# A change to a kernel

A Trainium2 kernel in Tile for eight cores. Each change is traced through the code before it is run; then its result is given, and at the end why.

## The inputs

From the reference program:

~~~python
kernel_name = 'mk_adj_resnorm_d1_adj_r2_eda5fe'
~~~

The reference program's inputs, by name, type and shape, before any split over the cores:

~~~text
x: bfloat16 [64, 128, 512]
adj: bfloat16 [64, 128, 128]
L0_gnn_n2e_q_w: bfloat16 [512, 512]
L0_gnn_n2e_q_b: bfloat16 [512]
L0_gnn_n2e_k_w: bfloat16 [512, 512]
L0_gnn_n2e_k_b: bfloat16 [512]
L0_gnn_n2e_v_w: bfloat16 [512, 512]
L0_gnn_n2e_v_b: bfloat16 [512]
L0_gnn_e2n_q_w: bfloat16 [512, 512]
L0_gnn_e2n_q_b: bfloat16 [512]
L0_gnn_e2n_k_w: bfloat16 [512, 512]
L0_gnn_e2n_k_b: bfloat16 [512]
L0_gnn_e2n_v_w: bfloat16 [512, 512]
L0_gnn_e2n_v_b: bfloat16 [512]
L0_gnn_norm1_g: bfloat16 [512]
L0_gnn_norm1_b: bfloat16 [512]
L0_gnn_norm2_g: bfloat16 [512]
L0_gnn_norm2_b: bfloat16 [512]
L0_gnn_norm3_g: bfloat16 [512]
L0_gnn_norm3_b: bfloat16 [512]
L0_gnn_ffn_w1: bfloat16 [2048, 512]
L0_gnn_ffn_b1: bfloat16 [2048]
L0_gnn_ffn_w2: bfloat16 [512, 2048]
L0_gnn_ffn_b2: bfloat16 [512]
~~~

## The kernel

This version passes the check below.

~~~python
from concourse import mybir
import concourse.bass as bass
import concourse.replica_groups as rg
from concourse.libnrt import PhysicalAddress
from concourse.masks import make_identity
BF = mybir.dt.bfloat16
F32 = mybir.dt.float32
ACT = mybir.ActivationFunctionType
OP = mybir.AluOpType
AX = mybir.AxisListType
ADD_MIN = None
NG = 8
P = 128
D = 512
H = 8
EPS = 1e-5
NEG = -1e30
def input_shard_spec():
    ax = ("core_a", "core_b", "hbm")
    return {"x": (ax, None, None), "adj": (ax, None, None)}
def kernel(tc, ins, outs):
    nc = tc.nc
    out = outs[0][:]
    W = {k[len("L0_gnn_"):]: v[:] for k, v in ins.items() if k.startswith("L0_gnn_")}
    x, adj = ins["x"][:], ins["adj"][:]
    import contextlib
    es = contextlib.ExitStack()
    with es:
        const = es.enter_context(tc.sbuf_pool(name="const", bufs=1))
        wp = es.enter_context(tc.sbuf_pool(name="wp", bufs=1))
        act = es.enter_context(tc.sbuf_pool(name="act", bufs=2))
        att = es.enter_context(tc.sbuf_pool(name="att", bufs=2))
        sml = es.enter_context(tc.sbuf_pool(name="sml", bufs=4))
        ps_s = es.enter_context(tc.psum_pool(name="ps_s", bufs=4))
        ps_t = es.enter_context(tc.psum_pool(name="ps_t", bufs=2))
        ps_m = es.enter_context(tc.psum_pool(name="ps_m", bufs=2))
        dram = es.enter_context(tc.tile_pool(name="dram", bufs=1, space=bass.MemoryType.DRAM))
        idb = const.tile([P, P], BF, name="idb")
        make_identity(nc, idb[:])
        warm = const.tile([P, 1], F32, name="warm")
        nc.vector.memset(warm[:], 0.0)
        wz = const.tile([P, D], BF, name="wz")
        nc.vector.memset(wz[:], 0.0)
        ones = const.tile([P, 1], BF, name="ones")
        nc.vector.memset(ones[:], 1.0)
        epst = const.tile([P, 1], F32, name="epst")
        nc.vector.memset(epst[:], EPS)
        mhalf = const.tile([P, 1], F32, name="mhalf")
        nc.gpsimd.memset(mhalf[:], -0.5)
        xn = const.tile([P, NG, D], BF, name="xn")
        xr = x.rearrange("g p f -> p g f")
        rowsA = ["n2e_q_b", "n2e_k_b"]
        rowsB = ["e2n_q_b", "e2n_k_b", "norm1_g", "norm1_b", "norm2_g", "norm2_b", "ffn_b1"]
        NA, NR = 8, 4 * 6 + 16 + 8
        NB = NR - NA
        vrowA = const.tile([NA, P], BF, name="vrowA")
        vrowB = att.tile([P, 4, P], BF, name="vrowB", tag="bb", bufs=1)[0:NB, 0, :]
        col = {}
        def load_rows(names, t, r0, base, eng):
            for nme in names:
                n = W[nme].shape[0] // P
                eng.dma_start(out=t[r0 - base:r0 - base + n, :], in_=W[nme].rearrange("(c p) -> c p", p=P))
                col[nme] = r0
                r0 += n
        bcn = ["n2e_v_b", "e2n_v_b", "norm2_g", "norm2_b", "ffn_b2", "norm3_g", "norm3_b"]
        bc = {nme: const.tile([P, D], BF, name="bc_" + nme) for nme in bcn}
        def load_bc(nme, eng):
            eng.dma_start(out=bc[nme][:], in_=W[nme].unsqueeze(0).to_broadcast([P, D]))
        xT = [const.tile([P, 4, D], BF, name=f"xT{h}") for h in range(2)]
        wT = {}
        for nme in ["n2e_q_w", "n2e_k_w", "n2e_v_w"]:
            wT[nme] = wp.tile([P, 4, D], BF, name="T_" + nme)
        wE = wp.tile([P, 4, 3, D], BF, name="wE")
        w1T = wp.tile([P, 4, 2048], BF, name="w1T")
        w2T = wp.tile([P, 16, D], BF, name="w2T")
        def load_T(dst, src):
            nc.sync.dma_start_transpose(out=dst, in_=src)
        def load_E(k, nme):
            load_T(wE[:, :, k, :], W[nme])
        def load_w1(j):
            load_T(w1T[:, :, j * 256:j * 256 + 256], W["ffn_w1"][j * 256:j * 256 + 256, :])
        def load_w2(j):
            load_T(w2T[:, j * 4:j * 4 + 4, :], W["ffn_w2"][:, j * 512:j * 512 + 512])
        xrows = x.rearrange("g p f -> (g p) f")
        load_rows(rowsA, vrowA, 0, 0, nc.scalar)
        load_rows(rowsB, vrowB, NA, NA, nc.gpsimd)
        adn = const.tile([P, NG, P], BF, name="adn")
        load_T(xT[0][:, :, 0:256], xrows[0:256, :])
        load_T(wT["n2e_q_w"][:], W["n2e_q_w"])
        load_T(wT["n2e_k_w"][:], W["n2e_k_w"])
        ar = adj.rearrange("g p f -> p g f")
        nc.scalar.dma_start(out=adn[:, 0:2, :], in_=ar[:, 0:2, :])
        load_bc("n2e_v_b", nc.sync)
        load_T(wT["n2e_v_w"][:], W["n2e_v_w"])
        load_T(xT[0][:, :, 256:512], xrows[256:512, :])
        nc.sync.dma_start(out=adn[:, 2:8, :], in_=ar[:, 2:8, :])
        PE, DVE, SCA, POOL, SP = (mybir.EngineType.PE, mybir.EngineType.DVE, mybir.EngineType.Activation, mybir.EngineType.Pool,
                                  mybir.EngineType.SP)
        vcol = const.tile([P, NR], F32, name="vcol")
        vcolb = const.tile([P, NR], BF, name="vcolb")
        def do_vcol(vrow, r0, n):
            pt = ps_t.tile([P, 8, P], BF, name="tp", tag="tp")
            nc.tensor.transpose(pt[:, 0, 0:n], vrow, idb[0:n, 0:n])
            nc.vector.tensor_copy(vcol[:, r0:r0 + n], pt[:, 0, 0:n])
            nc.vector.tensor_copy(vcolb[:, r0:r0 + n], pt[:, 0, 0:n])
        def vc(nme, c):
            k = col[nme] + c
            return vcol[:, k:k + 1]
        def w1_lhs(ic, f):
            return w1T[:, ic, f * P:f * P + P]
        def w2_rhs(f):
            return w2T[:, f, :]
        def k2_lhs(ic, oc):
            return wE[:, ic, 0, oc * P:oc * P + P]
        def v2_rhs(ic):
            return wE[:, ic, 1, :]
        def q2_lhs(ic, oc):
            return wE[:, ic, 2, oc * P:oc * P + P]
        def n2e_lhs(nme):
            return lambda ic, oc: wT[nme][:, ic, oc * P:(oc + 1) * P]
        mB = const.tile([P, NG, P], BF, name="mB")
        mBT = const.tile([P, NG, P], BF, name="mBT")
        r3 = const.tile([P, NG, D], BF, name="r3")
        k2b = const.tile([P, 4], F32, name="k2b")
        v2b = const.tile([P, D], F32, name="v2b")
        cb2 = const.tile([P, D], BF, name="cb2")
        qT = [act.tile([P, 4, D], BF, name="qT", tag="qT") for h in range(2)]
        kT = [act.tile([P, 4, D], BF, name="kT", tag="kT") for h in range(2)]
        q2T = [act.tile([P, 4, D], BF, name="q2T", tag="q2T") for h in range(2)]
        k2T = [act.tile([P, 4, D], BF, name="k2T", tag="k2T") for h in range(2)]
        n1T = [act.tile([P, 4, D], BF, name="n1T", tag="n1T") for h in range(2)]
        n2T = [act.tile([P, 4, D], BF, name="n2T", tag="n2T") for h in range(2)]
        def do_masks(lo, hi):
            nc.vector.tensor_scalar(out=mB[:, lo:hi, :], in0=adn[:, lo:hi, :], scalar1=0.0, scalar2=NEG, op0=OP.is_le, op1=OP.mult)
            pt = ps_t.tile([P, NG, P], BF, name="tp", tag="tp")
            for g in range(lo, hi):
                nc.tensor.transpose(pt[:, g, :], mB[:, g, :], idb[:])
            nc.vector.tensor_copy(mBT[:, lo:hi, :], pt[:, lo:hi, :])
        def proj_units(dst, wt, src, bias, pr):
            ts = slice(pr * 256, pr * 256 + 256)
            def one(o2):
                pm = ps_m.tile([P, 2, 256], F32, name="mm", tag="mm")
                for k in range(2):
                    for ic in range(4):
                        nc.tensor.matmul(pm[:, k, :], lhsT=wt(ic, o2 * 2 + k), rhs=src[:, ic, ts],
                                         start=(ic == 0), stop=(ic == 3))
                for k in range(2):
                    nc.scalar.activation(dst[:, o2 * 2 + k, ts], pm[:, k, :], ACT.Identity, bias=bias(o2 * 2 + k))
            return [lambda o2=o2: one(o2) for o2 in range(2)]
        def e2n_bias():
            b0 = col["norm1_b"]
            bb = att.tile([P, 4, P], BF, name="bb", tag="bb", bufs=1)
            nc.gpsimd.tensor_copy(out=bb[:], in_=vcolb[:, b0:b0 + 4].unsqueeze(2).to_broadcast([P, 4, P]))
            def keys():
                pm = ps_m.tile([P, D], F32, name="mm", tag="mm")
                for oc in range(4):
                    for ic in range(4):
                        nc.tensor.matmul(pm[:, oc:oc + 1], lhsT=k2_lhs(ic, oc), rhs=vcolb[:, b0 + ic:b0 + ic + 1],
                                         start=(ic == 0), stop=(ic == 3))
                kb = col["e2n_k_b"]
                nc.vector.tensor_tensor(out=k2b[:], in0=pm[:, 0:4], in1=vcol[:, kb:kb + 4], op=OP.add)
            def values():
                pm = ps_m.tile([P, D], F32, name="mm", tag="mm")
                for ic in range(4):
                    nc.tensor.matmul(pm[:], lhsT=bb[:, ic, :], rhs=v2_rhs(ic), start=(ic == 0), stop=(ic == 3))
                nc.vector.tensor_tensor(out=v2b[:], in0=pm[:], in1=bc["e2n_v_b"][:], op=OP.add)
            return [keys, values]
        def e2n_gain(ic):
            kv = wE[:, ic, 0:2, :]
            nc.vector.tensor_scalar(out=kv, in0=kv, scalar1=vc("norm1_g", ic), scalar2=None, op0=OP.mult)
        def n2_affine(hf, lo, hi, eng):
            for c in range(4):
                t = n2T[hf][:, c, lo * P:hi * P]
                eng.tensor_scalar(out=t, in0=t, scalar1=vc("norm2_g", c), scalar2=vc("norm2_b", c), op0=OP.mult, op1=OP.add)
        class Att:
            def __init__(self, kind, g):
                self.kind, self.g = kind, g
                self.hf, self.gi = divmod(g, 4)
                self.ts = slice(self.gi * P, (self.gi + 1) * P)
                if kind == 1:
                    self.q, self.k, self.mask, self.wv, self.src = qT[self.hf], kT[self.hf], mBT, (lambda ic: wT["n2e_v_w"][:, ic, :]), xT[self.hf]
                else:
                    self.q, self.k, self.mask, self.wv, self.src = q2T[self.hf], k2T[self.hf], mB, v2_rhs, n1T[self.hf]
            def scores(self):
                self.sc = [ps_s.tile([P, 4, P], F32, name="sc", tag="sc") for _ in range(2)]
                self.nmx = sml.tile([P, H], F32, name="nmx", tag="nmx")
                for a in range(2):
                    r = slice(64 * a, 64 * a + 64)
                    for c in range(4):
                        nc.tensor.matmul(self.sc[a][:, c, :], lhsT=self.q[r, c, self.ts], rhs=self.k[r, c, self.ts],
                                         start=True, stop=True)
            def maskmax(self, lo, hi):
                for c in range(lo, hi):
                    for a in range(2):
                        h = 2 * c + a
                        nc.vector.tensor_tensor_reduce(out=self.sc[a][:, c, :], in0=self.sc[a][:, c, :],
                                                       in1=self.mask[:, self.g, :], scale=-0.125, scalar=3e38,
                                                       op0=OP.add, op1=OP.min, accum_out=self.nmx[:, h:h + 1])
            def vproj(self, pool, tag):
                self.v = att.tile([P, D], BF, name="v", tag="v", bufs=3)
                self.pv = pm = pool.tile([P, D], F32, name="pv", tag=tag)
                for ic in range(4):
                    nc.tensor.matmul(pm[:], lhsT=self.src[:, ic, self.ts], rhs=self.wv(ic),
                                     start=(ic == 0), stop=(ic == 3))
                vb = bc["n2e_v_b"] if self.kind == 1 else v2b
                nc.vector.tensor_tensor(out=self.v[:], in0=pm[:], in1=vb[:], op=OP.add)
            def exp(self, a):
                if a == 0:
                    self.w = att.tile([P, 2, 4, P], BF, name="w", tag="w")
                for c in range(4):
                    h = 2 * c + a
                    nc.scalar.activation(self.w[:, a, c, :], self.sc[a][:, c, :], ACT.Exp, bias=self.nmx[:, h:h + 1],
                                         scale=-1.0)
            def wtrans(self):
                self.wt = att.tile([P, 2, 4, P], BF, name="wt", tag="wt")
                nc.sync.dma_start_transpose(out=self.wt[:].rearrange("p a c f -> p (a c) f"),
                                            in_=self.w[:].rearrange("p a c f -> p (a c f)"))
            def sums(self, pv):
                if pv is None:
                    pv = ps_t.tile([P, D], F32, name="pv", tag="tp")
                for h in range(H):
                    nc.tensor.matmul(pv[:, h:h + 1], lhsT=self.wt[:, h % 2, h // 2, :], rhs=ones[:], start=True, stop=True)
                self.smp = pv
            def recip(self):
                self.rs = sml.tile([P, H], F32, name="rs", tag="rs")
                nc.vector.reciprocal(self.rs[:], self.smp[:, 0:H])
            def av(self, pool, tag):
                self.pav = pool.tile([P, H, 64], F32, name="av", tag=tag)
                for h in range(H):
                    nc.tensor.matmul(self.pav[:, h, :], lhsT=self.wt[:, h % 2, h // 2, :],
                                     rhs=self.v[:, h * 64:(h + 1) * 64], start=True, stop=True)
            def zmul(self):
                self.z = att.tile([P, D], BF, name="z", tag="z")
                nc.vector.tensor_tensor(out=self.z[:].rearrange("p (h d) -> p h d", h=H), in0=self.pav[:],
                                        in1=self.rs[:].unsqueeze(2).to_broadcast([P, H, 64]), op=OP.mult)
            def resid(self):
                nc.gpsimd.tensor_tensor(out=self.z[:], in0=self.z[:], in1=xn[:, self.g, :], op=OP.add)
            def bn_stats(self):
                self.st = sml.tile([P, 6], F32, name="st", tag="st")
                nc.vector.bn_stats(self.st[:], self.z[:])
            def bn_aggr(self):
                self.mv = sml.tile([P, 2], F32, name="mv", tag="mv")
                self.rstd = sml.tile([P, 1], F32, name="rstd", tag="rstd")
                nc.vector.bn_aggr(self.mv[:], self.st[:])
                nc.gpsimd.tensor_scalar(out=self.rstd[:], in0=self.mv[:, 1:2], scalar1=EPS, scalar2=None, op0=OP.add)
                nc.gpsimd.tensor_tensor(out=self.rstd[:], in0=self.rstd[:], in1=mhalf[:], op=OP.pow)
            def apply(self):
                self.n = att.tile([P, D], BF, name="n1", tag="n1")
                nc.vector.tensor_scalar(out=self.n[:], in0=self.z[:], scalar1=self.mv[:, 0:1], scalar2=self.rstd[:],
                                        op0=OP.subtract, op1=OP.mult)
            def to_T(self):
                dst = (n1T if self.kind == 1 else n2T)[self.hf][:, :, self.ts]
                nc.sync.dma_start_transpose(out=dst, in_=self.n[:])
            def mk_r3(self, bias):
                if self.kind == 2:
                    nc.gpsimd.tensor_tensor(out=r3[:, self.g, :], in0=self.n[:], in1=bc["norm2_g"][:], op=OP.mult)
                    if bias:
                        res_b(self.g)
        def res_b(g):
            nc.gpsimd.tensor_tensor(out=r3[:, g, :], in0=r3[:, g, :], in1=cb2[:], op=OP.add)
        def ln_stats_act(z, mv, rstd):
            st = sml.tile([P, 6], F32, name="st", tag="st")
            nc.vector.bn_stats(st[:], z)
            nc.vector.bn_aggr(mv[:], st[:])
            sd = sml.tile([P, 1], F32, name="sd", tag="sd")
            nc.scalar.activation(sd[:], mv[:, 1:2], ACT.Sqrt, bias=epst[:])
            return sd
        def ln_stats(z, mv, rstd):
            st = sml.tile([P, 6], F32, name="st", tag="st")
            nc.vector.bn_stats(st[:], z)
            nc.vector.bn_aggr(mv[:], st[:])
            nc.gpsimd.tensor_scalar(out=rstd[:], in0=mv[:, 1:2], scalar1=EPS, scalar2=None, op0=OP.add)
            nc.gpsimd.tensor_tensor(out=rstd[:], in0=rstd[:], in1=mhalf[:], op=OP.pow)
        def ln(z, dst):
            mv = sml.tile([P, 2], F32, name="mv", tag="mv")
            rstd = sml.tile([P, 1], F32, name="rstd", tag="rstd")
            ln_stats(z, mv, rstd)
            nc.vector.tensor_scalar(out=dst, in0=z, scalar1=mv[:, 0:1], scalar2=rstd[:], op0=OP.subtract, op1=OP.mult)
        def run(units):
            for u in units:
                u()
        fq = []
        def fill(n):
            for _ in range(n):
                if fq:
                    fq.pop(0)()
        order = [(1, g) for g in range(NG)] + [(2, g) for g in range(NG)]
        jobs = [Att(k, g) for k, g in order]
        def J(i):
            return jobs[i] if 0 <= i < len(jobs) else None
        hTs = [None, None]
        def ffn1_units(hf, parts):
            hTs[hf] = act.tile([P, 16, D], BF, name="hT", tag="hT", bufs=1)
            def one(f, lo, hi):
                ts = slice(lo * P, hi * P)
                pool, tag = ((ps_m, "mm"), (ps_t, "tp"))[(f // 4 + hf) % 2]
                pm = pool.tile([P, 2, 256], F32, name="mf", tag=tag)[:, :, 0:(hi - lo) * P]
                for k in range(2):
                    for ic in range(4):
                        nc.tensor.matmul(pm[:, k, :], lhsT=w1_lhs(ic, f + k), rhs=n2T[hf][:, ic, ts],
                                         start=(ic == 0), stop=(ic == 3))
                for k in range(2):
                    nc.scalar.activation(hTs[hf][:, f + k, ts], pm[:, k, :], ACT.Gelu, bias=vc("ffn_b1", f + k))
            return [lambda f=f, lo=lo, hi=hi: one(f, lo, hi) for lo, hi in parts for f in range(0, 16, 2)]
        zf = [None] * NG
        def ffn2_units(g, pool, tag, ident):
            hf, gi = divmod(g, 4)
            st = {}
            def piece(q):
                if q == 0:
                    st["pm"] = pool.tile([P, D], F32, name="y", tag=tag)
                    if ident:
                        nc.tensor.matmul(st["pm"][:], lhsT=idb[:], rhs=r3[:, g, :], start=True, stop=False)
                for f in range(q * 4, q * 4 + 4):
                    nc.tensor.matmul(st["pm"][:], lhsT=hTs[hf][:, f, gi * P:(gi + 1) * P], rhs=w2_rhs(f),
                                     start=(f == 0 and not ident), stop=(f == 15))
                if q == 3 and ident:
                    zf[g] = st["pm"]
                elif q == 3:
                    zf[g] = att.tile([P, D], F32, name="zf", tag="zf", bufs=4)
                    nc.vector.tensor_tensor(out=zf[g][:], in0=st["pm"][:], in1=r3[:, g, :], op=OP.add)
            return [lambda q=q: piece(q) for q in range(4)]
        def slot(t, f1=1, f2=1):
            a, b, c, d = J(t), J(t - 1), J(t - 2), J(t - 3)
            pool, tag = ps_t, "tp"
            if a:
                a.scores()
            if b:
                b.exp(0)
                b.exp(1)
                b.wtrans()
            if a:
                a.maskmax(0, 2)
            if a:
                a.vproj(pool, tag)
            if d:
                d.bn_stats()
            fill(f1)
            if c:
                c.sums(a.pv if a else None)
                c.av(pool, tag)
            if a:
                a.maskmax(2, 3)
            if d:
                d.bn_aggr()
            if c:
                c.recip()
            if a:
                a.maskmax(3, 4)
            if c:
                c.zmul()
                c.resid()
            if d:
                d.apply()
                d.to_T()
                d.mk_r3(t >= 15)
            fill(f2)
        def xb(g):
            nc.vector.tensor_tensor(out=xn[:, g, :], in0=xn[:, g, :], in1=bc["norm3_b"][:], op=OP.add)
        def groups(g):
            cc = cch[0]
            return [(1, 8, cc.sems[g])] if g < NG - 1 else [(1, 4, cc.sems[g]), (4, 8, cc.sems[NG])]
        class Fin:
            def __init__(self, g):
                self.g = g
            def s1(self):
                g = self.g
                self.mv = sml.tile([P, 2], F32, name="mv", tag="mv")
                self.rstd = sml.tile([P, 1], F32, name="rstd", tag="rstd")
                if g < 7:
                    ln_stats(zf[g][:], self.mv, self.rstd)
                else:
                    self.sd = ln_stats_act(zf[g][:], self.mv, self.rstd)
            def s2(self):
                g = self.g
                n3 = att.tile([P, D], BF, name="n3", tag="n1")
                nc.vector.scalar_tensor_tensor(out=n3[:], in0=zf[g][:], scalar=self.mv[:, 0:1], in1=bc["norm3_g"][:],
                                               op0=OP.subtract, op1=OP.mult)
                if g >= 7:
                    nc.vector.reciprocal(self.rstd[:], self.sd[:])
                self.t = att.tile([P, D], BF, name="t", tag="t")
                nc.vector.scalar_tensor_tensor(out=self.t[:], in0=n3[:], scalar=self.rstd[:], in1=xn[:, g, :],
                                               op0=OP.mult, op1=OP.add)
                self.mv2 = sml.tile([P, 2], F32, name="mv2", tag="mv2")
                self.rstd2 = sml.tile([P, 1], F32, name="rstd2", tag="rstd2")
                if g < 7:
                    ln_stats(self.t[:], self.mv2, self.rstd2)
                else:
                    self.sd2 = ln_stats_act(self.t[:], self.mv2, self.rstd2)
            def s3(self):
                if self.g >= 7:
                    nc.vector.reciprocal(self.rstd2[:], self.sd2[:])
                nc.vector.tensor_scalar(out=r3[:, self.g, :], in0=self.t[:], scalar1=self.mv2[:, 0:1],
                                        scalar2=self.rstd2[:], op0=OP.subtract, op1=OP.mult)
            def s4(self):
                g = self.g
                y = r3[:, g, :]
                cc = cch[0]
                for arm in tc.SwitchCoreId([mybir.EngineType.Pool, mybir.EngineType.SP], n=128):
                    lg = arm.logical
                    r = lg % 8
                    base = lg - r
                    root = PhysicalAddress.from_phys(rg.logical_to_physical_core_id(base, arm.node_id_4), node_id=arm.node_id_4)
                    if r == 0:
                        nc.sync.dma_start(out=out[g], in_=y)
                        if g == 0:
                            cc.wait_entry_barrier(synchronizes=[recv[g][:]])
                        dst = out.rearrange("(r g) p f -> r g p f", g=NG)
                        for lo, hi, sem in groups(g):
                            tot = 0
                            for k in range(lo, hi):
                                ph = rg.logical_to_physical_core_id(base + k, arm.node_id_4)
                                tot += bin(rg.get_dma_mask_from_physical(ph, root.phys)).count("1")
                            cc.wait_inc(sem, tot, acquire=[recv[g][lo - 1:hi - 1]])
                            nc.sync.dma_start(out=dst[lo:hi, g], in_=recv[g][lo - 1:hi - 1])
                    else:
                        cc.remote_dma(recv[g][r - 1], y, remote_sem=[sem for lo, hi, sem in groups(g) if lo <= r < hi][0], pid=root.pnc, routing_id=root.rid,
                                      dma_engine_mask=rg.get_dma_mask_from_physical(arm.pa.phys, root.phys))
        recv = [dram.tile([7, P, D], BF, name=f"recv{g}") for g in range(NG)]
        cch = []
        with tc.manual_schedule(engines={PE, DVE, SCA, POOL, SP}):
            def qk(p):
                h, pr = divmod(p, 2)
                return (proj_units(qT[h], n2e_lhs("n2e_q_w"), xT[h], lambda c: vc("n2e_q_b", c), pr)
                        + proj_units(kT[h], n2e_lhs("n2e_k_w"), xT[h], lambda c: vc("n2e_k_b", c), pr))
            def qk2(p):
                h, pr = divmod(p, 2)
                return (proj_units(q2T[h], q2_lhs, xT[h], lambda c: vc("e2n_q_b", c), pr)
                        + proj_units(k2T[h], k2_lhs, n1T[h], lambda c: k2b[:, c:c + 1], pr))
            nc.scalar.activation(warm[:], warm[:], ACT.Exp)
            pw = ps_s.tile([P, D], F32, name="pw", tag="sc")
            for _ in range(8):
                nc.tensor.matmul(pw[:], lhsT=wz[:, 0:P], rhs=wz[:], start=True, stop=True)
            do_vcol(vrowA[:], 0, NA)
            u = qk(0)
            run(u[:2])
            do_masks(0, 2)
            run(u[2:])
            fq += qk(1)
            load_T(xT[1][:], xrows[512:1024, :])
            nc.sync.dma_start(out=xn[:, 0:4, :], in_=xr[:, 0:4, :])
            slot(0)
            do_masks(2, NG)
            do_vcol(vrowB, NA, NB)
            load_E(0, "e2n_k_w")
            load_bc("e2n_v_b", nc.sync)
            slot(1)
            fq += qk(2)
            load_E(1, "e2n_v_w")
            slot(2)
            load_E(2, "e2n_q_w")
            nc.sync.dma_start(out=xn[:, 4:8, :], in_=xr[:, 4:8, :])
            slot(3)
            fq += e2n_bias() + qk(3) + qk2(0)
            load_w1(0)
            slot(4, 1, 2)
            e2n_gain(0)
            e2n_gain(1)
            load_w1(1)
            slot(5, 2, 2)
            e2n_gain(2)
            e2n_gain(3)
            for p in range(4):
                if p < 3:
                    fq += qk2(p + 1)
                load_bc(bcn[2 + p], nc.sync)
                if p < 3:
                    load_w1(2 + 2 * p)
                slot(6 + 2 * p)
                if p == 3:
                    n2_affine(0, 0, 1, nc.gpsimd)
                if p == 2:
                    nc.gpsimd.tensor_tensor(out=cb2[:], in0=bc["norm2_b"][:], in1=bc["ffn_b2"][:], op=OP.add)
                if p < 3:
                    load_w1(3 + 2 * p)
                else:
                    load_bc(bcn[6], nc.sync)
                slot(7 + 2 * p)
            n2_affine(0, 1, 2, nc.gpsimd)
            u = ffn1_units(0, ((0, 2), (2, 4)))
            fq += u
            slot(14, 2, 0)
            for j in range(4):
                load_w2(j)
            fill(4)
            n2_affine(0, 2, 4, nc.vector)
            fill(10)
            for g in range(4):
                xb(g)
                res_b(g)
                fq += ffn2_units(g, ps_m, "mm", False)
            fin = [Fin(g) for g in range(NG)]
            slot(15, 2, 1)
            slot(16, 4, 0)
            fin[0].s1()
            slot(17, 4, 0)
            fin[0].s2()
            fin[1].s1()
            n2_affine(1, 0, 2, nc.vector)
            slot(18, 5, 0)
            fin[0].s3()
            fin[1].s2()
        with tc.collective(replica_groups=[list(range(8))], shared_outs=[r[:] for r in recv], sems=NG + 1) as cc, \
                tc.manual_schedule(engines={PE, DVE, SCA, POOL, SP}):
            cch.append(cc)
            fin[0].s4()
            hu = ffn1_units(1, ((0, 2), (2, 3), (3, 4)))
            run(hu[:2])
            fin[2].s1()
            n2_affine(1, 2, 4, nc.vector)
            fin[1].s3()
            fin[1].s4()
            fin[2].s2()
            fin[3].s1()
            run(hu[2:4])
            fin[2].s3()
            fin[2].s4()
            fin[3].s2()
            run(hu[4:6])
            fin[3].s3()
            fin[3].s4()
            for g in range(4, NG):
                xb(g)
            run(hu[6:16])
            for g in range(4, NG):
                if g == 7:
                    run(hu[16:])
                run(ffn2_units(g, ps_s, "sc", True))
                fin[g].s1()
                fin[g].s2()
                fin[g].s3()
                fin[g].s4()
~~~

## The check

Each version is built for the chip and then run in the instruction-level simulator with its race detector on. The run must end, and the outputs must be finite and agree with the reference within bounds. A version can fail by a data race, a semaphore race, a deadlock, NaN or inf, wrong values, a read of memory that it has not written, or a refusal by the build. The simulator fills memory that was never written with NaN and refuses most reads of bytes that still belong to an earlier tile. Tile gives a tile its slot at its first write; tiles of one tag take their slots in the order in which the code first writes them, while other ready work may be reordered; a deadlock over slots is found when the kernel is built.

## Change 1, to the kernel above

~~~diff
--- before.py
+++ after.py
@@ -43,6 +43,8 @@
         nc.vector.memset(wz[:], 0.0)
         ones = const.tile([P, 1], BF, name="ones")
         nc.vector.memset(ones[:], 1.0)
+        mone = const.tile([P, H], F32, name="mone")
+        nc.gpsimd.memset(mone[:], -1.0)
         epst = const.tile([P, 1], F32, name="epst")
         nc.vector.memset(epst[:], EPS)
         mhalf = const.tile([P, 1], F32, name="mhalf")
@@ -175,6 +177,7 @@
         class Att:
             def __init__(self, kind, g):
                 self.kind, self.g = kind, g
+                self.nacc = 6 if 3 <= (kind - 1) * NG + g < 13 else H
                 self.hf, self.gi = divmod(g, 4)
                 self.ts = slice(self.gi * P, (self.gi + 1) * P)
                 if kind == 1:
@@ -183,6 +186,8 @@
                     self.q, self.k, self.mask, self.wv, self.src = q2T[self.hf], k2T[self.hf], mB, v2_rhs, n1T[self.hf]
             def scores(self):
                 self.sc = [ps_s.tile([P, 4, P], F32, name="sc", tag="sc") for _ in range(2)]
+                self.sm = sml.tile([P, H], F32, name="sm", tag="sm")
+                self.rs = sml.tile([P, H], F32, name="rs", tag="rs")
                 self.nmx = sml.tile([P, H], F32, name="nmx", tag="nmx")
                 for a in range(2):
                     r = slice(64 * a, 64 * a + 64)
@@ -210,20 +215,27 @@
                 for c in range(4):
                     h = 2 * c + a
                     nc.scalar.activation(self.w[:, a, c, :], self.sc[a][:, c, :], ACT.Exp, bias=self.nmx[:, h:h + 1],
-                                         scale=-1.0)
+                                         scale=-1.0, **({"accum_out": self.sm[:, h:h + 1]} if h < self.nacc else {}))
             def wtrans(self):
                 self.wt = att.tile([P, 2, 4, P], BF, name="wt", tag="wt")
                 nc.sync.dma_start_transpose(out=self.wt[:].rearrange("p a c f -> p (a c) f"),
                                             in_=self.w[:].rearrange("p a c f -> p (a c f)"))
             def sums(self, pv):
-                if pv is None:
-                    pv = ps_t.tile([P, D], F32, name="pv", tag="tp")
-                for h in range(H):
+                if self.nacc == H:
+                    return
+                for h in range(self.nacc, H):
                     nc.tensor.matmul(pv[:, h:h + 1], lhsT=self.wt[:, h % 2, h // 2, :], rhs=ones[:], start=True, stop=True)
                 self.smp = pv
+            def recip_acc(self):
+                if self.nacc == H:
+                    nc.vector.reciprocal(self.rs[:], self.sm[:])
+                else:
+                    k = self.nacc
+                    nc.gpsimd.tensor_tensor(out=self.rs[:, 0:k], in0=self.sm[:, 0:k], in1=mone[:, 0:k], op=OP.pow)
             def recip(self):
-                self.rs = sml.tile([P, H], F32, name="rs", tag="rs")
-                nc.vector.reciprocal(self.rs[:], self.smp[:, 0:H])
+                k = self.nacc
+                if k < H:
+                    nc.vector.reciprocal(self.rs[:, k:H], self.smp[:, k:H])
             def av(self, pool, tag):
                 self.pav = pool.tile([P, H, 64], F32, name="av", tag=tag)
                 for h in range(H):
@@ -293,15 +305,17 @@
             hTs[hf] = act.tile([P, 16, D], BF, name="hT", tag="hT", bufs=1)
             def one(f, lo, hi):
                 ts = slice(lo * P, hi * P)
-                pool, tag = ((ps_m, "mm"), (ps_t, "tp"))[(f // 4 + hf) % 2]
-                pm = pool.tile([P, 2, 256], F32, name="mf", tag=tag)[:, :, 0:(hi - lo) * P]
-                for k in range(2):
+                w = (hi - lo) * P
+                n = D // w
+                pool, tag = ((ps_m, "mm"), (ps_t, "tp"))[(f // (2 * n) + hf) % 2]
+                pm = pool.tile([P, n, w], F32, name="mf", tag=tag)
+                for k in range(n):
                     for ic in range(4):
                         nc.tensor.matmul(pm[:, k, :], lhsT=w1_lhs(ic, f + k), rhs=n2T[hf][:, ic, ts],
                                          start=(ic == 0), stop=(ic == 3))
-                for k in range(2):
+                for k in range(n):
                     nc.scalar.activation(hTs[hf][:, f + k, ts], pm[:, k, :], ACT.Gelu, bias=vc("ffn_b1", f + k))
-            return [lambda f=f, lo=lo, hi=hi: one(f, lo, hi) for lo, hi in parts for f in range(0, 16, 2)]
+            return [lambda f=f, lo=lo, hi=hi: one(f, lo, hi) for lo, hi in parts for f in range(0, 16, 4 // (hi - lo))]
         zf = [None] * NG
         def ffn2_units(g, pool, tag, ident):
             hf, gi = divmod(g, 4)
@@ -354,6 +368,8 @@
                 d.apply()
                 d.to_T()
                 d.mk_r3(t >= 15)
+            if b:
+                b.recip_acc()
             fill(f2)
         def xb(g):
             nc.vector.tensor_tensor(out=xn[:, g, :], in0=xn[:, g, :], in1=bc["norm3_b"][:], op=OP.add)
@@ -467,8 +483,6 @@
                 if p < 3:
                     load_w1(2 + 2 * p)
                 slot(6 + 2 * p)
-                if p == 3:
-                    n2_affine(0, 0, 1, nc.gpsimd)
                 if p == 2:
                     nc.gpsimd.tensor_tensor(out=cb2[:], in0=bc["norm2_b"][:], in1=bc["ffn_b2"][:], op=OP.add)
                 if p < 3:
@@ -476,15 +490,17 @@
                 else:
                     load_bc(bcn[6], nc.sync)
                 slot(7 + 2 * p)
-            n2_affine(0, 1, 2, nc.gpsimd)
-            u = ffn1_units(0, ((0, 2), (2, 4)))
+                if p == 2:
+                    n2_affine(0, 0, 1, nc.gpsimd)
+            n2_affine(0, 1, 2, nc.vector)
+            u = ffn1_units(0, ((0, 1), (1, 2), (2, 4)))
             fq += u
             slot(14, 2, 0)
             for j in range(4):
                 load_w2(j)
-            fill(4)
+            fill(5)
             n2_affine(0, 2, 4, nc.vector)
-            fill(10)
+            fill(9)
             for g in range(4):
                 xb(g)
                 res_b(g)
@@ -521,10 +537,10 @@
             fin[3].s4()
             for g in range(4, NG):
                 xb(g)
-            run(hu[6:16])
+            run(hu[6:12])
             for g in range(4, NG):
                 if g == 7:
-                    run(hu[16:])
+                    run(hu[12:])
                 run(ffn2_units(g, ps_s, "sc", True))
                 fin[g].s1()
                 fin[g].s2()
~~~

### Trace

1. Hunks in order.
 - `mone`: a new const tile `[P, H]` F32, memset to -1.0 on gpsimd.
 - `self.nacc`: 6 for job indices 3..12, otherwise 8.
 - `scores`: creates `sm` (new tag in `sml`, bufs 4) and `rs` (existing tag, created earlier than before).
 - `exp`: an optional `accum_out` into `sm[:, h:h+1]`.
 - `sums`, `recip_acc`, `recip`: the matmul sums shrink to columns 6..7 or vanish. Reciprocals are split between gpsimd pow, vector from `sm`, and vector from PSUM.
 - `ffn1_units`: the PSUM tile becomes `[P, n, w]`, the bank alternates by `f // (2 * n)`, and the step is `4 // (hi - lo)`.
 - `slot`: `b.recip_acc()` is added before `fill(f2)`.
 - `n2_affine(0, 0, 1)` moves from after slot 12 to after slot 11. `n2_affine(0, 1, 2)` moves to vector.
 - FFN1 parts of half 0 become `((0, 1), (1, 2), (2, 4))`, and the fills become 5 and 9.
 - The `hu` slices become 6:12 and 12:.

2. Space and new operands. `mone` adds 32 bytes per partition and `sm` adds 4 x 32.
 - const is about 42.9 KB, wp 57.3 KB, act 65.5 KB, att 26.6 KB and sml 1.2 KB, about 193.6 KB in all.
 - The Trainium skill's SBUF page gives about 208 KiB usable (212,992 bytes), so the addition fits.
 - `mone` is written before any job and read as `mone[:, 0:k]` with k = 6. Both pow inputs and the output are SBUF F32, so gpsimd touches no PSUM. The kernel already uses `op=OP.pow` on gpsimd.

3. Are all columns of `sm` written before they are read? `h = 2 * c + a`.
 - With nacc 8, a = 0 writes 0,2,4,6 and a = 1 writes 1,3,5,7. `nc.vector.reciprocal(self.rs[:], self.sm[:])` reads all eight, all written.
 - With nacc 6, c = 3 gives h = 6 and 7, which get no `accum_out`, and gpsimd reads only `self.sm[:, 0:k]`, columns 0..5.
 - In `slot`, `b.exp(0)` and `b.exp(1)` precede `b.recip_acc()`, so the order is a traced write-read dependency on one tile. No unwritten column is read.

4. Is the accumulated value the right one? The accumulator output adds the fp32 results along the free dimension, and each call covers one `[P, 128]` block, which is one head. The destination is F32.
 - The old sum used bf16-rounded weights from `wt`. The new one uses unrounded fp32, a relative difference well below bf16 resolution after averaging.
 - Each row's own extremum contributes exp(0) = 1, so the pow base is positive and not near zero. No NaN arises from -1.0.

5. `sums` with `pv`. The old `if pv is None` branch is gone. When could `pv` be None at a matmul? nacc is 6 for c = job 3..12, so t = c + 2 runs 5..14.
 - Job `a` = J(t) exists up to t = 15, so `a.pv` is a tile in every such slot.
 - At t = 16 and 17, c is job 14 and 15, with nacc 8, and `if self.nacc == H: return` fires first. Job 13 at t = 15 also returns.
 - For t = 5..14 the matmuls write `pv[:, 6:8]` after `vproj`'s DVE add has read the tile, a traced WAR, and `recip` reads exactly `self.smp[:, k:H]`, the same two columns.
 - The start flags clear bits only. The projection group in that bank has closed and has been evacuated, so nothing is lost.

6. `rs` coverage and lifetime. For job 3, gpsimd pow writes 0:6 in slot 4 and vector writes 6:8 in slot 5, then `c.zmul()` reads all eight in slot 5 after `c.recip()`. For job 0, vector writes all eight in slot 1 and `zmul` reads in slot 2. For job 15, slot 16 writes and slot 17 reads.
 - At most two `rs` tiles are live against bufs 4. First writes go in job order. `sm` lives within one slot. Slots cannot run out.

7. Could `recip_acc` close a cycle on gpsimd or vector? In slot t, gpsimd order is `c.resid`, d's rstd operations, `mk_r3`, then b's pow. That pow waits only for ScalarE's exp of b, which needs `maskmax` of slot t-1. The next `zmul`, in slot t+1, waits for this pow. Every edge points backward in program order, so no cycle forms.

8. PSUM tags in slot 14. Its f1 fill is two units at f = 0 and 4 with n = 4: `f // (2 * n)` is 0 for both, so both use `ps_m`. The two `ps_t` slots stay with `pv` and `av`, as needed while `sums` holds `pv`.
 - Later, f = 8 and 12 take `ps_t` after slot 14's `recip` and `zmul` have been issued, so those slots are released without needing anything later. No slot deadlock.
 - In slot 15 the fills are FFN2 pieces on `ps_m`, not `ps_t`.

9. FFN1 shapes. For a one-group part, w = 128, n = 4, tile `[P, 4, 128]` F32 is 2048 bytes, one bank, and f is 0,4,8,12 with f + k reaching 15. For a two-group part, n = 2, step 2, f reaches 14 and f + k reaches 15. Each accumulation group (ic 0..3) completes before the next k starts, so a `start` in the same bank clears no open group. The activation loop covers all n columns, so `hTs` is fully written.

10. Fill counts. Is the queue empty before slot 14? After slot 3 it holds 0; 10 are added, and slots 4 and 5 pop 3 and 4, leaving 3. For p = 0..2, 4 are added and 4 popped each time; p = 3 pops the last 3. It is empty.
 - Units for half 0: 4 + 4 + 8 = 16. Pops are 2 + 5 + 9 = 16.
 - `n2_affine(0, 2, 4, nc.vector)` is issued after 7 units, and the first unit reading groups 2..3 is index 8. It comes in time.

11. Moved affines. Job 8 (group 0) runs `to_T` as d at t = 11, so `n2T[0]` columns 0:128 are written in slot 11, and `if p == 2` after `slot(7 + 2 * p)` is just after that. Group 1 is written in slot 12, and its affine is after slot 13. Groups 2 and 3 come in slots 13 and 14, before the (2, 4) affine.
 - Each group is scaled once, before its first FFN1 reader in slot 14 or later. `mk_r3` reads `self.n`, not `n2T`.
 - Vector's affine waits for slot 12's transpose on SP, which depends on no later vector instruction.

12. Half 1: `((0, 2), (2, 3), (3, 4))` now yields 8 + 4 + 4 = 16 units. The slices 0:2, 2:4, 4:6, 6:12 and 12: cover them all. Groups 4..5 are complete by index 7, group 6 by index 11, and group 7 comes in `hu[12:]` before its FFN2. `n2_affine(1, 2, 4)` precedes index 8. The collective and its semaphores are untouched.

13. Weighing. The riskiest new access is the gpsimd pow on `sm` beside the two PSUM sum columns. It is closed by the matching `0:k` and `k:H` ranges and by `b.exp` preceding `b.recip_acc`. The unit counts agree in both halves. What remains is how the builder treats ScalarE's `accum_out`, which the printed lines do not show. The forecast is a pass.

Verdict before the run: it passes the check (chance of passing: 88 in 100).

### Result

The version passed the check.

## Why change 1 passed

A near version was refused by the build:

~~~text
AssertionError: tensor_tensor on nc.gpsimd: divide with in0 dt.float32, in1 dt.float32 and out dt.float32 has no Pool-engine datapath: with a floating-point out the Pool engine runs only pow, or add, subtract and mult on floating-point inputs (neuron-cc: NCC_IBIR766 "the Pool engine only supports pow/add/subtract/mult for float TensorTensor", or NCC_IXCG966 / NCC_IXCG083 when in0 is a 32- or 64-bit integer); use nc.vector.tensor_tensor
~~~

From that version to this one:

~~~diff
--- before.py
+++ after.py
@@ -44,6 +44,6 @@
         ones = const.tile([P, 1], BF, name="ones")
         nc.vector.memset(ones[:], 1.0)
-        onesf = const.tile([P, H], F32, name="onesf")
-        nc.gpsimd.memset(onesf[:], 1.0)
+        mone = const.tile([P, H], F32, name="mone")
+        nc.gpsimd.memset(mone[:], -1.0)
         epst = const.tile([P, 1], F32, name="epst")
         nc.vector.memset(epst[:], EPS)
@@ -232,5 +232,5 @@
                 else:
                     k = self.nacc
-                    nc.gpsimd.tensor_tensor(out=self.rs[:, 0:k], in0=onesf[:, 0:k], in1=self.sm[:, 0:k], op=OP.divide)
+                    nc.gpsimd.tensor_tensor(out=self.rs[:, 0:k], in0=self.sm[:, 0:k], in1=mone[:, 0:k], op=OP.pow)
             def recip(self):
                 k = self.nacc
~~~

The easiest place to break was the new Pool instruction in `recip_acc`. The near version took the reciprocal as `op=OP.divide` over `onesf`, and the build refused it. Its message gives the deciding rule: with a floating-point output, the Pool engine runs only pow, or add, subtract and mult on floating-point inputs.

This version writes `in0=self.sm[:, 0:k], in1=mone[:, 0:k], op=OP.pow` with `mone` set to -1.0. That is the same reciprocal through an operation the message allows. All three operands are F32 SBUF tiles, so the Trainium skill's PSUM page, which bars GpSimd from PSUM, is respected. The PSUM columns stay on `nc.vector.reciprocal(self.rs[:, k:H], self.smp[:, k:H])`.

The values hold as well. With `nacc` 6, the guard `if h < self.nacc` writes `sm` columns 0 to 5, the range pow reads. The two remaining sums come from `for h in range(self.nacc, H)`, that is 6 and 7. With `nacc` 8 all eight columns are accumulated. Each row contains one exp of about zero, so the pow base is about 1 or more. `b.recip_acc()` follows `b.exp(0)` and `b.exp(1)`, and `zmul` reads `rs` a slot later. A run on a chip: not run.

The trace in hindsight. The forecast was right. Step 2 decided it: pow on gpsimd with SBUF F32 operands, already used by the kernel; steps 3 and 6 close the column ranges.

Step 7 is false twice. "gpsimd order is `c.resid`, d's rstd operations": `d.bn_aggr()` stands before `c.zmul()` and `c.resid()`, so the rstd operations come first. "that pow waits only for ScalarE's exp of b": it also needs the memset of `mone` and, from the fifth job on, a free `rs` slot of four. Both are earlier work, so no cycle follows.

The counts in steps 2, 5, 8 to 10 and 12 recount correctly. The result settles step 13's open doubt on `accum_out` for this build and simulator.

To carry over. When a floating-point reciprocal moves to the Pool engine as a `tensor_tensor`, check that the operation is one the build allows there (pow, or add, subtract and mult) and that every column it reads was accumulated beforehand.
